# A change to a kernel

A Trainium2 kernel in raw Bass. Each change is traced through the code before it is run; then its result is given, and at the end why.

## The inputs

From the reference program:

~~~python
kernel_name = 'mk_seq_preln_d4_jaxref_r8_30f0a4'
~~~

The reference program's inputs, by name, type and shape:

~~~text
L0_attn_x: float32 [16, 256, 128]
L0_attn_gamma: float32 [128]
L0_attn_w_q: float32 [128, 1024]
L0_attn_w_kv: float32 [128, 2048]
L0_attn_null_kv: float32 [16, 4, 64]
L0_attn_q_scale: float32 [64]
L0_attn_k_scale: float32 [64]
L0_attn_w_out: float32 [1024, 128]
L0_ffn_w1: float32 [128, 512]
L0_ffn_b1: float32 [512]
L0_ffn_w2: float32 [512, 128]
L0_ffn_b2: float32 [128]
L1_attn_Wc_down: float32 [128, 64]
L1_attn_Wq_up: float32 [64, 128]
L1_attn_Wkv_up: float32 [64, 16]
L1_attn_Wc_proj: float32 [128, 128]
L1_ffn_w1_w: float32 [512, 128]
L1_ffn_w1_s: float32 [512]
L1_ffn_w2_w: float32 [512, 128]
L1_ffn_w2_s: float32 [512]
L1_ffn_h1_w: float32 [512, 512]
L1_ffn_h1_s: float32 [512]
L1_ffn_h2_w: float32 [512, 512]
L1_ffn_h2_s: float32 [512]
L1_ffn_w3_w: float32 [128, 512]
L1_ffn_w3_s: float32 [128]
L2_attn_W_qkv: float32 [128, 3072]
L2_attn_b_qkv: float32 [3072]
L2_attn_W_out: float32 [1024, 128]
L2_attn_b_out: float32 [128]
L2_ffn_gate_w: float32 [8, 128]
L2_ffn_gate_b: float32 [8]
L2_ffn_w1: float32 [8, 512, 128]
L2_ffn_b1: float32 [8, 512]
L2_ffn_w2: float32 [8, 128, 512]
L2_ffn_b2: float32 [8, 128]
L3_attn_w_in: float32 [384, 128]
L3_attn_b_in: float32 [384]
L3_attn_w_out: float32 [128, 128]
L3_attn_b_out: float32 [128]
L3_ffn_W_r: float32 [128, 128]
L3_ffn_W_k: float32 [128, 128]
L3_ffn_W_v: float32 [128, 128]
L3_ffn_mu_r: float32 [128]
L3_ffn_mu_k: float32 [128]
~~~

## The kernel

This version passes the check below. Parts that the changes do not touch are left out, as marked.

~~~python
from contextlib import ExitStack
import numpy as np
import concourse.bass as bass
from concourse import mybir
ALU = mybir.AluOpType
ACT = mybir.ActivationFunctionType
F32 = mybir.dt.float32
F32R = mybir.dt.float32r
BF16 = mybir.dt.bfloat16
X = mybir.AxisListType.X
NSEQ = 16
NT = 2 * NSEQ
# ... lines 13 to 23 left out
class Port:
    def __init__(self, eng, own):
        self.e, self.seen, self.own, self.n = eng, {}, own, 0
    def wait_ge(self, sem, n):
        if n > self.seen.get(id(sem), 0):
            self.seen[id(sem)] = n
            self.e.wait_ge(sem, n)
# ... lines 31 to 36 left out
class Psum:
    def __init__(self, banks, full, out):
        self.banks, self.full, self.out = banks, full, out
        self.n, self.turn, self.table = [0] * 8, {}, {}
    def take(self, pe, ring, *name):
        k = self.turn.get(ring, 0)
        self.turn[ring] = k + 1
        b = ring[k % len(ring)]
        pe.wait_ge(self.out[b], self.n[b])
        self.n[b] += 1
        self.table[name] = (b, self.n[b])
        return self.banks[b]
# ... lines 49 to 53 left out
    def read(self, *name):
        b, n = self.table[name]
        return self.out[b], n
    def full_of(self, *name):
        return self.full[self.table[name][0]]
# ... lines 59 to 71 left out
        tick += 1
    return out
def places(order, key):
    at = {}
    for w in order:
        k = key(*w)
        if k is not None:
            at[k] = len(at) + 1
    return at
class Wide:
    def __init__(self, K, s, kind, loads=()):
        self.K, self.s, self.kind = K, s, kind
# ... lines 84 to 93 stand in the diff
            items.append((16 * b, 0, "prep", (b,), last))
            for u in range(4):
                items.append((16 * b + first + 4 * u, 1, "unit", (b, u), unit))
        self.order = ticks(items + [(at, 3, "load", (ld,), ld.parts) for at, ld in loads])
        sb = K.scratch
        self.zT = [sb(f"zT{s}_{i}", [128, 512], F32R) for i in range(3)]
        self.QH, self.QL, self.KH, self.KL = (
            [sb(f"{n}{s}_{i}", [128, 2, 256], F32R) for i in range(4)] for n in ("QH", "QL", "KH", "KL"))
        self.MT = [sb(f"MT{s}_{i}", [128, 256], F32R) for i in range(2)]
        self.KB = sb(f"KB{s}", [128, 8, 256] if kind == 0 else [128, 2, 128], F32R)
        self.OT = [sb(f"OT{s}_{i}", [128, 2, 256], F32) for i in range(2)]
        self.z = [sb(f"z{s}_{i}", [128, 2, 128], F32) for i in range(4 if kind == 0 else 2)]
        self.V = [sb(f"V{s}_{i}", [128, 2, 4, 65], F32) for i in range(4)]
        self.w = 384 if self.causal else 512
        self.P = [sb(f"P{s}_{i}", [128, self.w], F32) for i in range(6)]
        self.O = [sb(f"O{s}_{i}", [128, 2, 256], F32) for i in range(3)]
        self.rs = [sb(f"rs{s}_{i}", [128, 2, 2], F32) for i in range(2)]
        self.hi_in, self.ones, self.op, self.z_hi, self.kb_in = (
            K.sem(f"{n}{s}") for n in ("hi_in", "ones", "op", "z_hi", "kb_in"))
        if kind == 0:
            self.raw = [sb(f"raw{s}_{i}", [128, 512], F32) for i in range(6)]
            self.sqr = [sb(f"sqr{s}_{i}", [128, 512], F32) for i in range(3)]
            self.sm = [sb(f"sm{s}_{i}", [128, 64], F32) for i in range(4)]
            self.ss = [sb(f"ss{s}_{i}", [128, 48], F32) for i in range(4)]
            self.sn = [sb(f"sn{s}_{i}", [128, 64], F32) for i in range(2)]
            self.pn = [sb(f"pn{s}_{i}", [128, 2, 96], F32R) for i in range(2)]
            self.pnT = [sb(f"pnT{s}_{i}", [96, 256], F32R) for i in range(2)]
            self.nvs = sb(f"nvs{s}", [96, 2, 1040], F32R)
            self.on = sb(f"on{s}", [128, 128], F32R)
            self.sqs, self.unitq, self.nul, self.pnull, self.rec, self.m_sm, self.nvs_in, self.snl = (
                K.sem(f"{n}{s}") for n in ("sqs", "unitq", "nul", "pnull", "rec", "m_sm", "nvs_in", "snl"))
        else:
            self.beff = sb(f"beff{s}", [1, 128], F32)
            self.bo = sb(f"bo{s}", [1, 128], F32)
# ... lines 128 to 134 stand in the diff
        if self.kind == 0:
            self.nvs_at = self.K.chunks(self.nvs_in, 3)
        self.kb_at = self.K.chunks(self.kb_in, 5 if self.kind == 0 else 1)
    def zi(self, b, i):
        return self.K.nb[self.s] + (4 * b + 2 + i if self.kind == 0 else 2 * b + i)
    def part(self, name, k):
        n = k - self.tk.get(name, 99)
        return n if 0 <= n < {"qk": 2, "turn": 2, "mx": 2, "st": 2, "pv": 2}.get(name, 1) else None
    def half(self, h):
        return slice(64 * (h % 2), 64 * (h % 2) + 64), h // 2
    def pe(self, pe):
# ... lines 146 to 153 left out
        K = self.K
        ps = K.ps.take(pe, self.G, "beff")
# ... lines 156 to 160 left out
    def tok3(self, ps, b, o):
        K, z = self.K, self.zT[b % 3]
        for i in range(2):
            c = slice(128 * i, 128 * i + 128)
            p = K.mm3(ps[:, 256 * i:256 * i + 256], (z[:, c], z[:, 256 + 128 * i:384 + 128 * i]), K.W(K.wA, o, 256))
        return p
    def pe_prep(self, pe, b, k):
        K, s, z = self.K, self.s, self.z[(2 * b + 1 if self.kind == 0 else b) % len(self.z)]
# ... lines 169 to 175 left out
        if k == self.sn_at:
# ... lines 177 to 179 left out
            for i in range(2):
                c, d = slice(128 * i, 128 * i + 128), slice(256 + 128 * i, 384 + 128 * i)
# ... lines 182 to 184 left out
    def pe_unit(self, pe, b, u, k):
        K, s, g, kind = self.K, self.s, 4 * b + u, self.kind
        zT, QH, QL, KH, KL = self.zT[b % 3], self.QH[g % 4], self.QL[g % 4], self.KH[g % 4], self.KL[g % 4]
        n = self.part("qk", k)
        if n is not None:
            ps = K.ps.take(pe, self.G, "qk", s, g, n)
            pe.wait_ge(*K.ps.read("zT", s, b))
            K.weights(pe, "a0")
            self.tok3(ps, b, 1024 * n + 256 * u).then_inc(K.ps.full_of("qk", s, g, n), 1)
        n = self.part("turn", k)
        if n is not None:
            ps = K.ps.take(pe, self.G, "qkT", s, g, n)
            if kind == 0:
                pe.wait_ge(self.unitq, 2 * g + n + 1)
                raw = self.raw[(2 * g + n) % 6]
                for pr in range(2):
                    for i in range(2):
                        p = K.tr(ps[:, 256 * pr + 128 * i:256 * pr + 128 * i + 128],
                                 raw[:, 256 * i + 128 * pr:256 * i + 128 * pr + 128])
            else:
                pe.wait_ge(*K.ps.read("zT", s, b))
                K.weights(pe, "a2")
                for pr in range(2):
                    p = K.mm3(ps[:, 256 * pr:256 * pr + 256], K.W(K.wA, 1024 * n + 256 * u + 128 * pr, 128),
                              (zT[:, 0:256], zT[:, 256:512]))
            p.then_inc(K.ps.full_of("qkT", s, g, n), 1)
        if self.part("v", k) is not None:
            ps = K.ps.take(pe, self.G, "v", s, g)
# ... lines 213 to 233 stand in the diff
            if kind == 0:
                pe.wait_ge(self.m_sm, g + 1)
            else:
                for h in range(4):
                    pe.wait_ge(*K.ps.read("mx", s, g, h))
            for i in range(2):
                p = K.tr(ps[:, 128 * i:128 * i + 128], fv(nm[:, i, :]))
            if kind == 0:
                pe.wait_ge(self.pnull, g + 1)
                for i in range(2):
                    p = K.tr(ps[0:96, 256 + 128 * i:384 + 128 * i], fv(self.pn[g % 2][:, i, :]))
# ... lines 245 to 251 stand in the diff
        if self.part("OT", k) is not None:
            ps = K.ps.take(pe, self.G, "OT", s, g)
            O = self.O[g % 3]
            for pr in range(2):
                pe.wait_ge(*K.ps.read("pv", s, g, pr))
                for i in range(2):
                    p = K.tr(ps[:, 256 * pr + 128 * i:256 * pr + 128 * i + 128], O[:, i, 128 * pr:128 * pr + 128])
            p.then_inc(K.ps.full_of("OT", s, g), 1)
        if self.part("out", k) is not None:
            y = K.ps.take(pe, self.AC, *self.y(b)) if u == 0 else K.ps.ap(*self.y(b))
            pe.wait_ge(*K.ps.read("OT", s, g))
            if u == 0 and kind == 2:
                pe.wait_ge(self.one_in, 1)
                pe.wait_ge(*K.ps.read("beff"))
                for i in range(2):
                    K.acc(y[:, 128 * i:128 * i + 128], self.one[:, :], self.beff[:, :], start=i == 0)
            for i in range(2):
                for pr in range(2):
                    p = K.acc(y[:, 128 * i:128 * i + 128], self.OT[g % 2][:, pr, 128 * i:128 * i + 128],
# ... lines 271 to 282 stand in the diff
                K.acc(ps[par][:, w * pr:w * pr + w], QH[r, pr, 0:128] if n else QH[r, pr, 128:256], KH[r, pr, 0:w])
        for pr in range(2):
            for par in range(2):
# ... lines 286 to 302 stand in the diff
            for n in range(4):
                for par in range(2):
                    r = slice(64 * par, 64 * par + 64)
                    kb = self.KB[r, 2 * u + pr, ks] if kind == 0 else self.KB[r, pr, :]
                    l, m = ((KH[r, pr, ks], QH[r, pr, q:256]), (KL[r, pr, ks], QH[r, pr, q:256]),
# ... lines 308 to 317 stand in the diff
                K.acc(pv[:, 130 * qt:130 * qt + 130], self.pnT[g % 2][:, 128 * qt:128 * qt + 128],
                      self.nvs[:, 0, 260 * u + 130 * pr:260 * u + 130 * pr + 130], start=qt == 0)
        pe.wait_ge(*K.ps.read("v", s, g))
        pe.wait_ge(self.ones, 4)
        for par in range(2):
            h = 2 * pr + par
            pe.wait_ge(*K.ps.read("st", s, g, h))
            PP = self.P[(4 * g + h) % 6]
            for qt in range(2):
                blocks = [(0, 128 * qt)]
                if not self.causal:
                    blocks.append((1, 256 + 128 * qt))
                elif qt == 1:
                    blocks.append((1, 256))
                o = pv[:, 130 * qt + 65 * par:130 * qt + 65 * par + 65]
                for n, (kt, c) in enumerate(blocks):
                    p = K.acc(o, PP[:, c:c + 128], V[:, kt, h, :], start=kind == 2 and n == 0 and qt == 0 and par == 0)
        p.then_inc(K.ps.full_of("pv", s, g, pr), 1)
    def out_done(self, g):
        if g % 4 == 3:
            return self.K.ps.filled(*self.y(g // 4))
        return self.op, 3 * (g // 4) + g % 4 + 1
# ... lines 340 to 350 left out
    def act_kb(self, ac):
        K, kind, e = self.K, self.kind, ac.e
        for c in range(5 if kind == 0 else 1):
            n = self.kb_at + c
            K.staged(ac, n)
            if kind == 2:
                o, i = self.KB[:, :, :].rearrange("p a c -> p (a c)"), K.stg[n % 2][:, 0:256]
            elif c < 4:
                o, i = self.KB[:, 2 * c:2 * c + 2, :].rearrange("p a c -> p (a c)"), K.stg[n % 2][:, :]
            else:
                o, i = self.on[:, :], K.stg[n % 2][:, 0:128]
            e.activation(o, i, ACT.Copy).then_inc(self.kb_in, 1)
    def act_prep(self, ac, b, k):
        K, s, e = self.K, self.s, ac.e
# ... lines 365 to 374 left out
        if k == self.sn_at:
            if b >= 2:
                ac.wait_ge(self.snl, 4 * (b - 2) + 4)
# ... lines 378 to 380 left out
    def act_unit(self, ac, b, u, k):
        K, s, g, e, kind = self.K, self.s, 4 * b + u, ac.e, self.kind
        n = self.part("qk", k)
        if n is not None:
            at = 2 * g + n
            if at >= 6:
                ac.wait_ge(*K.ps.filled("qkT", s, (at - 6) // 2, (at - 6) % 2))
            if at >= 3:
                ac.wait_ge(self.sqs, at - 2)
            ac.wait_ge(*K.ps.filled("qk", s, g, n))
            e.activation(self.sqr[at % 3][:, :], K.ps.ap("qk", s, g, n)[:, :], ACT.Square)
            e.activation(self.raw[at % 6][:, :], K.ps.ap("qk", s, g, n)[:, :], ACT.Copy).then_inc(
                K.ps.out_of("qk", s, g, n), 1)
        n = self.part("turn", k)
        if n is not None:
            if g >= 4:
                ac.wait_ge(*K.ps.filled("st", s, g - 4, 3))
            hi, ps = (self.KH if n else self.QH)[g % 4], K.ps.ap("qkT", s, g, n)
            ac.wait_ge(*K.ps.filled("qkT", s, g, n))
# ... lines 400 to 403 left out
            else:
                for pr in range(2):
                    i = e.activation(hi[:, pr, :], ps[:, 256 * pr:256 * pr + 256], ACT.Identity,
                                     bias=K.pc("a2_bk" if n else "a2_bq", 2 * u + pr))
            i.then_inc(self.hi_in, 1)
        if self.part("v", k) is not None:
            if g >= 4:
                ac.wait_ge(*K.ps.filled("pv", s, g - 4, 1))
# ... lines 412 to 415 left out
        if kind == 0 and k == self.tk["mx"] + 2:
            sm = self.sm[g % 4]
            if g >= 4:
                ac.wait_ge(self.pnull, g - 3)
            ac.wait_ge(self.nul, g + 1)
            e.activation(sm[:, 32:48], sm[:, 16:32], ACT.Exp).then_inc(self.rec, 1)
        if self.part("mT", k) is not None:
            ps = K.ps.ap("mT", s, g)
            if g >= 2:
                ac.wait_ge(*K.ps.filled("pv" if kind == 0 else "st", s, g - 2, 1 if kind == 0 else 3))
            ac.wait_ge(*K.ps.filled("mT", s, g))
            i = e.activation(self.MT[g % 2][:, :], ps[:, 0:256], ACT.Copy)
            if kind == 0:
                i = e.activation(self.pnT[g % 2][:, :], ps[0:96, 256:512], ACT.Copy)
            i.then_inc(K.ps.out_of("mT", s, g), 1)
        n = self.part("st", k)
        if n is not None:
            for h in (2 * n, 2 * n + 1):
                at = 4 * g + h
                if at >= 6:
                    ac.wait_ge(*K.ps.filled("pv", s, (at - 6) // 4, (at - 6) % 4 // 2))
                ac.wait_ge(*K.ps.filled("st", s, g, h))
                e.activation(self.P[at % 6][:, :], K.ps.ap("st", s, g, h)[:, 0:self.w], ACT.Exp, bias=0.0,
                             scale=1.0 if kind == 0 else 0.125).then_inc(K.ps.out_of("st", s, g, h), 1)
        if self.part("OT", k) is not None:
            if g >= 2:
                ac.wait_ge(*self.out_done(g - 2))
            ac.wait_ge(*K.ps.filled("OT", s, g))
            e.activation(self.OT[g % 2][:, :, :].rearrange("p a c -> p (a c)"), K.ps.ap("OT", s, g)[:, :],
                         ACT.Copy).then_inc(K.ps.out_of("OT", s, g), 1)
    def dve(self, dv):
        K, e = self.K, dv.e
# ... lines 448 to 463 left out
        K, s, e = self.K, self.s, dv.e
# ... lines 465 to 493 left out
    def dve_unit(self, dv, b, u, k):
        K, s, g, e, kind = self.K, self.s, 4 * b + u, dv.e, self.kind
        n = self.part("qk", k - 1)
        if n is not None:
            at = 2 * g + n
            dv.wait_ge(*K.ps.read("qk", s, g, n))
            e.tensor_reduce(self.ss[g % 4][:, 8 * n:8 * n + 8], self.sqr[at % 3][:, :].rearrange("p (a c) -> p a c", c=64),
                            X, ALU.add).then_inc(self.sqs, 1)
        n = self.part("turn", k)
        if n is not None:
            ps = K.ps.ap("qkT", s, g, n)
            hi, lo = (self.KH if n else self.QH)[g % 4], (self.KL if n else self.QL)[g % 4]
            dv.wait_ge(self.hi_in, 2 * g + n + 1)
# ... lines 507 to 510 left out
            else:
                for pr in range(2):
                    i = e.scalar_tensor_tensor(lo[:, pr, :], ps[:, 256 * pr:256 * pr + 256],
                                               K.pc("a2_bk" if n else "a2_bq", 2 * u + pr), fv(hi[:, pr, :]), ALU.add,
                                               ALU.subtract)
            i.then_inc(K.ps.out_of("qkT", s, g, n), 1)
        if kind == 0 and k == self.tk["mx"] - 1:
            self.dve_null(dv, b, u)
        n = self.part("mx", k)
        if n is not None:
            if kind == 0:
                self.dve_mx0(dv, g, n)
            else:
                nm = K.nm[g % 2]
                if g >= 2:
                    dv.wait_ge(*K.ps.filled("mT", s, g - 2))
                dv.wait_ge(K.nm_in, 2)
                for par in range(2):
                    ps = K.ps.ap("mx", s, g, 2 * n + par)
                    dv.wait_ge(*K.ps.filled("mx", s, g, 2 * n + par))
                    e.tensor_reduce(nm[:, :, 64 * par + n], ps[:, :].rearrange("p (t c) -> p t c", t=2), X, ALU.max,
                                    negate=True).then_inc(K.ps.out_of("mx", s, g, 2 * n + par), 1)
        n = self.part("pv", k)
        if n is not None:
            self.dve_pv(dv, g, n)
        if self.part("out", k) is not None and u == 3:
# ... lines 537 to 539 left out
    def dve_mx0(self, dv, g, n):
        K, s, e, sm = self.K, self.s, dv.e, self.sm[g % 4]
        w, o = (128, 0) if n else (256, 4)
        for par in range(2):
            ps = K.ps.ap("mx", s, g, 2 * n + par)
            dv.wait_ge(*K.ps.filled("mx", s, g, 2 * n + par))
            e.tensor_reduce(sm[:, o + 2 * par:o + 2 * par + 2], ps[:, 0:2 * w].rearrange("p (a c) -> p a c", a=2), X,
                            ALU.max, negate=True).then_inc(K.ps.out_of("mx", s, g, 2 * n + par), 1)
# ... lines 548 to 550 left out
        for j in range(4):
            dv.wait_ge(*K.ps.read("mx", s, g, j))
        if g >= 2:
            dv.wait_ge(*K.ps.filled("mT", s, g - 2))
        dv.wait_ge(K.nm_in, 2)
        dv.wait_ge(self.snl, g + 1)
        v = nm[:, :, :].rearrange("p t (r c) -> p t r c", r=2)[:, :, :, 0:2]
        e.tensor_tensor(v, sm[:, 0:8].rearrange("p (t r a) -> p t r a", t=2, r=2),
                        sm[:, 8:16].rearrange("p (t r a) -> p t r a", t=2, r=2), ALU.min).then_inc(self.m_sm, 1)
        dv.wait_ge(self.m_sm, g + 1)
        sn = sm[:, 16:32].rearrange("p (t r a n) -> p t r a n", t=2, r=2, a=2)
        for t in range(2):
            i = e.tensor_tensor(sn[:, t], sn[:, t],
                                fv(nm[:, t, :]).rearrange("p (r c) -> p r c", r=2)[:, :, 0:2].unsqueeze(3).to_broadcast(
                                    [128, 2, 2, 2]), ALU.add)
        i.then_inc(self.nul, 1)
    def dve_nvs(self, dv):
        K, e, v = self.K, dv.e, self.nvs
        for n, (a, b) in enumerate(((0, 512), (512, 1024), (1024, 1040))):
# ... lines 570 to 576 left out
            e.tensor_tensor(v[64:96, 0, a:b], s[64:96, 0:b - a], fv(v[64:96, 1, a:b]), ALU.subtract).then_inc(
                self.nvs_in, 1)
    def dve_pv(self, dv, g, pair):
        K, s, e = self.K, self.s, dv.e
        rs, O = self.rs[pair], self.O[g % 3]
        if g >= 3:
            dv.wait_ge(*K.ps.filled("OT", s, g - 3))
        dv.wait_ge(*K.ps.filled("pv", s, g, pair))
        v = K.ps.ap("pv", s, g, pair)[:, 0:260].rearrange("p (a c) -> p a c", c=65)
        n = dv.step(e.reciprocal(rs[:, :, :].rearrange("p t h -> p (t h)"), v[:, :, 64]))
        dv.after(n)
        e.tensor_tensor(O[:, :, 128 * pair:128 * pair + 128].rearrange("p t (h c) -> p t h c", c=64),
                        v[:, :, 0:64].rearrange("p (t h) c -> p t h c", t=2),
                        rs[:, :, :].unsqueeze(3).to_broadcast([128, 2, 2, 64]), ALU.mult).then_inc(
            K.ps.out_of("pv", s, g, pair), 1)
    def dve_null(self, dv, b, u):
        K, s, g, e, ss, sm = self.K, self.s, 4 * b + u, dv.e, self.ss[(4 * b + u) % 4], self.sm[(4 * b + u) % 4]
        rq = ss[:, 32:40].rearrange("p (t a r) -> p t r a", t=2, a=2).unsqueeze(4)
# ... lines 595 to 599 left out
        dv.wait_ge(self.unitq, 2 * g + 1)
        if g >= 4:
            dv.wait_ge(self.rec, g - 3)
        for t in range(2):
            d = dv.step(e.tensor_tensor(sn[:, t], snr[:, t], rq[:, t].to_broadcast([128, 2, 2, 2]), ALU.mult))
# ... lines 605 to 608 left out
        e.tensor_reduce(sm[:, 8:16], sm[:, 16:32].rearrange("p (a n) -> p a n", n=2), X, ALU.max, negate=True).then_inc(
            self.snl, 1)
    def pool(self, po):
        K, s, e = self.K, self.s, po.e
# ... lines 613 to 629 left out
            elif name == "load":
                a[0].pool(po, k)
    def pool_unit(self, po, g, k):
        K, s, e, ss = self.K, self.s, po.e, self.ss[g % 4]
        if k == 3:
            po.wait_ge(self.sqs, 2 * g + 2)
            d = po.step(e.tensor_scalar(ss[:, 16:32], ss[:, 0:16], 1e-24, None, ALU.max, ALU.bypass))
            po.after(d)
            d = po.step(e.tensor_tensor(ss[:, 32:48], ss[:, 16:32], K.nhalf[:, 0:16], ALU.pow))
            po.after(d)
            for n in range(2):
                raw = self.raw[(2 * g + n) % 6][:, :].rearrange("p (a c) -> p a c", c=64)
                r = ss[:, 32 + 8 * n:40 + 8 * n].unsqueeze(2).to_broadcast([128, 8, 64])
                e.tensor_tensor(raw, raw, r, ALU.mult).then_inc(self.unitq, 1)
        if k == self.tk["mx"] + 3:
            sm, pn = self.sm[g % 4], self.pn[g % 2]
            po.wait_ge(self.rec, g + 1)
            if g >= 2:
                po.wait_ge(*K.ps.filled("mT", s, g - 2))
            po.wait_ge(K.pn_in, 2)
            s6 = sm[:, 32:48].rearrange("p (t a) -> p t a", t=2)
            d = po.step(e.tensor_copy(pn[:, :, 0:8], s6))
            e.tensor_copy(pn[:, :, 64:72], s6)
            po.after(d)
            e.tensor_tensor(pn[:, :, 32:40], s6, fv(pn[:, :, 0:8]), ALU.subtract).then_inc(self.pnull, 1)
    def sp(self, sp):
        K, s = self.K, self.s
        K.stage_free(sp, s)
# ... lines 658 to 670 left out
class Narrow:
    def __init__(self, K, s, kind, loads=()):
        self.K, self.s, self.kind = K, s, kind
        if kind == 1:
            self.tk = {"zT": 5, "lt": 8, "raw": 11, "kz": 14}
            first = 14
        else:
            self.tk = {"zT": 5, "raw": 8, "v": 9}
            first = 11
        items = []
        for b in range(NSEQ):
            items.append((8 * b, 0, "prep", (b,), max(self.tk.values()) + 1))
# ... lines 683 to 694 left out
        self.P = [sb(f"P{s}_{i}", [128, 384], F32) for i in range(12)]
        self.Ts = [sb(f"Ts{s}_{i}", [128, 256], F32) for i in range(3)]
        self.O = [sb(f"O{s}_{i}", [128, 2, 128], F32) for i in range(3)]
        self.OT = [sb(f"OT{s}_{i}", [128, 256], F32) for i in range(2)]
        self.rs = [sb(f"rs{s}_{i}", [128, 8], F32) for i in range(2)]
        self.V = [sb(f"V{s}_{i}", [128, 2, 32 if kind == 1 else 168], F32) for i in range(4)]
        self.z_hi, self.clear, self.hi_in, self.qk8 = (K.sem(f"{n}{s}") for n in ("z_hi", "clear", "hi_in", "qk8"))
        self.v_in = K.sem(f"v_in{s}")
        if kind == 1:
            self.lt = [sb(f"lt{s}_{i}", [128, 512], F32R) for i in range(2)]
            self.l_hi = K.sem(f"l_hi{s}")
        else:
            self.row = sb(f"row{s}", [1, 640], F32)
            self.row_in, self.one_in = K.sem(f"row_in{s}"), K.sem(f"one_in{s}")
        K.end_scratch()
        self.scale = 8 ** -0.5
    M, S, G = (0, 1, 2), (3, 4, 5), (6, 7)
# ... lines 712 to 726 left out
        K = self.K
        ps = K.ps.take(pe, self.G, "beff3")
# ... lines 729 to 732 left out
    def pe_prep(self, pe, b, k):
        K, s, kind, zT, tk = self.K, self.s, self.kind, self.zT[b % 2], self.tk
        if k == tk["zT"]:
# ... lines 736 to 740 left out
        if kind == 1 and k == tk["lt"]:
# ... lines 742 to 746 left out
        if kind == 1 and k == tk["raw"]:
# ... lines 748 to 754 left out
        if kind == 1 and k == tk["kz"]:
            self.pe_turn(pe, b, self.ka[b % 3][:, :, :, :], "kz", s, b)
        if kind == 3 and k == tk["raw"]:
# ... lines 758 to 762 left out
            for i in range(2):
                K.acc(ps[:, 256 * i:256 * i + 256], self.row[:, 512:640], self.row[:, 0:256], start=i == 0)
            for i in range(2):
                hi, lo, w = zT[:, 128 * i:128 * i + 128], zT[:, 256 + 128 * i:384 + 128 * i], K.W(K.wS, 0, 256)
                K.acc(ps[:, 256 * i:256 * i + 256], hi, w[0])
                K.acc(ps[:, 256 * i:256 * i + 256], lo, w[0])
                p = K.acc(ps[:, 256 * i:256 * i + 256], hi, w[1])
            p.then_inc(K.ps.full_of("raw", s, b), 1)
        if kind == 3 and k == tk["v"]:
# ... lines 772 to 777 left out
        K = self.K
        ps = K.ps.take(pe, self.G, *name)
# ... lines 780 to 784 left out
    def pe_unit(self, pe, b, u, k):
        K, s, kind, g = self.K, self.s, self.kind, 4 * b + u
# ... lines 787 to 792 left out
        if k in (3, 4):
            n = k - 3
            ps = [K.ps.take(pe, self.M, "mx", s, g, 2 * n + i) for i in range(2)]
            pe.wait_ge(*K.ps.read("kz", s, at))
            pe.wait_ge(*K.ps.read("qT", s, g))
            pe.wait_ge(K.masks_in, 2)
# ... lines 799 to 803 left out
            for q, c in ((slice(128, 256), slice(0, 256)), (slice(0, 128), slice(256, 384))):
                for i in range(2):
                    r = slice(64 * n + 32 * i, 64 * n + 32 * i + 32)
                    p = K.acc(ps[i][:, c], qT[r, q], kz[r, 0:c.stop - c.start])
                    if c.start == 256:
                        p.then_inc(K.ps.full_of("mx", s, g, 2 * n + i), 1)
        if k == 7:
            for h in range(4):
                pe.wait_ge(*K.ps.read("mx", s, g, h))
            self.pe_turn(pe, b, qa[:, :, 4 * u:4 * u + 4, :], "q2", s, g)
        if k in (10, 11):
# ... lines 815 to 817 left out
            for i in range(2):
                if kind == 1:
                    gd = ps[i][:, :].rearrange("p (a c) -> p a c", c=256)[:, :, 0:128]
# ... lines 821 to 823 left out
            for kt, q, c in ((0, 0, 0), (1, 128, 256)):
                for i in range(2):
                    r = slice(64 * n + 32 * i, 64 * n + 32 * i + 32)
                    p = K.acc(ps[i][:, c:c + 256 - q], kz[r, 128 * kt:128 * kt + 128], q2[r, q:256])
                    if kt == 1:
                        p.then_inc(K.ps.full_of("st", s, g, 2 * n + i), 1)
        if k == 15:
            V = self.V[b % 4]
            pv = K.ps.take(pe, self.G, "pv", s, g)
            pe.wait_ge(*((self.v_in, b + 1) if kind == 1 else K.ps.read("v", s, b)))
            for kt in range(2):
                for h in range(4):
                    if kt == 0:
                        pe.wait_ge(*K.ps.read("st", s, g, h))
                    P, o = self.P[(4 * g + h) % 12], 0 if kind == 1 else 9 * (4 * u + h)
                    p = K.acc(pv[32 * h:32 * h + 32, 128 * kt:256], V[:, kt, o:o + 32],
                              P[:, 256:384] if kt else P[:, 0:256], start=kt == 0)
            p.then_inc(K.ps.full_of("pv", s, g), 1)
        if k == 18:
            ps = K.ps.take(pe, self.G, "pT", s, g)
            pe.wait_ge(*K.ps.read("pv", s, g))
# ... lines 845 to 847 left out
    def pe_final(self, pe, b, k):
        K, s = self.K, self.s
        if k == 0:
# ... lines 851 to 855 left out
            p.then_inc(K.ps.full_of("OT", s, b), 1)
        if k == 3:
            ps = K.ps.take(pe, self.G, *self.y(b))
            pe.wait_ge(*K.ps.read("OT", s, b))
# ... lines 860 to 881 left out
        ps = self.K.ps.ap("raw", self.s, b)
# ... lines 883 to 888 left out
    def act_prep(self, ac, b, k):
        K, s, kind, e, tk = self.K, self.s, self.kind, ac.e, self.tk
# ... lines 891 to 900 left out
        if k == tk["raw"]:
# ... lines 902 to 909 left out
            i.then_inc(self.hi_in, 1)
            if kind == 1:
                if b >= 4:
                    ac.wait_ge(*K.ps.filled("pv", s, 4 * (b - 4) + 3))
# ... lines 914 to 916 left out
        if kind == 1 and k == tk["kz"]:
            if b >= 4:
                ac.wait_ge(*K.ps.filled("st", s, 4 * (b - 4) + 3, 3))
            self.act_turn(ac, self.kz[b % 4], "kz", s, b)
        if kind == 3 and k == tk["v"]:
            if b >= 4:
                ac.wait_ge(*K.ps.filled("pv", s, 4 * (b - 4) + 3))
# ... lines 924 to 931 left out
    def act_unit(self, ac, b, u, k):
        K, s, g, e = self.K, self.s, 4 * b + u, ac.e
        if k == 0:
            if self.kind == 3:
                if g >= 8:
                    ac.wait_ge(*K.ps.filled("st", s, g - 8, 3))
                self.act_turn(ac, self.kz[g % 8], "kz", s, g)
            if g >= 4:
                ac.wait_ge(*K.ps.filled("mx", s, g - 4, 3))
            self.act_turn(ac, self.qT[g % 4], "qT", s, g)
        if k == 7:
            if g >= 4:
                ac.wait_ge(*K.ps.filled("st", s, g - 4, 3))
            self.act_turn(ac, self.q2[g % 4], "q2", s, g)
        if k in (10, 11):
            for h in (2 * k - 20, 2 * k - 19):
                if g >= 3:
                    ac.wait_ge(*K.ps.filled("pv", s, g - 3))
                ac.wait_ge(*K.ps.filled("st", s, g, h))
                e.activation(self.P[(4 * g + h) % 12][:, :], K.ps.ap("st", s, g, h)[:, 0:384], ACT.Exp, bias=0.0,
                             scale=self.scale).then_inc(K.ps.out_of("st", s, g, h), 1)
# ... lines 953 to 962 left out
        K, e = self.K, dv.e
# ... lines 964 to 979 left out
    def dve_prep(self, dv, b, k):
        K, s, kind, e, tk = self.K, self.s, self.kind, dv.e, self.tk
# ... lines 982 to 1001 left out
        if k == tk["raw"]:
            rq, rk = self.raw(b)
            qa, ka = self.qa[b % 3], self.ka[b % 3]
            dv.wait_ge(self.hi_in, b + 1)
# ... lines 1006 to 1012 left out
    def dve_unit(self, dv, b, u, k):
        K, s, g, e = self.K, self.s, 4 * b + u, dv.e
        if k in (3, 4):
            for h in (2 * k - 6, 2 * k - 5):
                ps, nm = K.ps.ap("mx", s, g, h), self.qa[b % 3][:, :, 4 * u + h, 24:25]
                dv.wait_ge(*K.ps.filled("mx", s, g, h))
                e.tensor_reduce(nm[:, 1], ps[:, 0:256], X, ALU.max, negate=True)
                e.tensor_reduce(nm[:, 0], ps[:, 256:384], X, ALU.max, negate=True).then_inc(K.ps.out_of("mx", s, g, h), 1)
        if k == 18:
# ... lines 1022 to 1026 left out
            if b >= 3 and u == 0:
                dv.wait_ge(*K.ps.filled("OT", s, b - 3))
# ... lines 1029 to 1033 left out
        K, e = self.K, dv.e
# ... lines 1035 to 1038 left out
    def pool(self, po):
        K, s, kind, e = self.K, self.s, self.kind, po.e
# ... lines 1041 to 1054 left out
        for name, a, k in self.order:
            if name == "prep":
# ... lines 1057 to 1060 left out
                if k == self.tk["raw"]:
                    qa, ka = self.qa[b % 3], self.ka[b % 3]
                    po.wait_ge(self.clear, len(self.V) + len(self.qa) + len(self.ka))
                    po.wait_ge(self.hi_in, b + 1)
# ... lines 1065 to 1076 left out
class Ffn:
    G = (0, 1, 2, 3, 4, 5, 6, 7)
    def base(self, K, s, items, loads):
        self.K, self.s = K, s
# ... lines 1081 to 1085 left out
        self.z_hi, self.y_in = K.sem(f"z_hi{s}"), K.sem(f"y_in{s}")
# ... lines 1087 to 1135 left out
        K, s = self.K, self.s
# ... lines 1137 to 1148 left out
        K, s = self.K, self.s
        ps = K.ps.take(pe, self.G, "zT", s, g)
# ... lines 1151 to 1155 left out
        K, s = self.K, self.s
# ... lines 1157 to 1161 left out
        K, s, zT = self.K, self.s, self.zT[g % 3]
# ... lines 1163 to 1166 left out
        K = self.K
        ps = K.ps.take(pe, self.G, *self.y(g))
# ... lines 1169 to 1172 left out
        K = self.K
# ... lines 1174 to 1176 left out
    def hidden_buffers(self, K, s, nhr):
        self.hf = [K.scratch(f"hf{s}_{i}", [128, 512], F32) for i in range(6)]
        self.hr = [K.scratch(f"hr{s}_{i}", [128, 2, 2, 512], F32R) for i in range(nhr)]
        self.h_hi, self.h_lo_v, self.h_lo_p = (K.sem(f"{n}{s}") for n in ("h_hi", "h_lo_v", "h_lo_p"))
# ... lines 1181 to 1213 left out
        K = self.K
# ... lines 1215 to 1220 left out
    def __init__(self, K, s, loads=()):
# ... lines 1222 to 1226 left out
        K, s, z = self.K, self.s, self.zT[g % 3]
# ... lines 1228 to 1242 left out
        K, s, e = self.K, self.s, ac.e
# ... lines 1244 to 1261 left out
        K, s = self.K, self.s
# ... lines 1263 to 1274 left out
class Ffn1(Ffn):
    def __init__(self, K, s, loads=()):
        self.base(K, s, [(12 * g, 0, "group", (g,), 20) for g in range(8)], loads)
        self.hidden_buffers(K, s, 5)
        self.gate = K.sem(f"gate{s}")
# ... lines 1280 to 1290 left out
        K, s, z = self.K, self.s, self.zT[g % 3]
# ... lines 1292 to 1315 left out
        K, s, e = self.K, self.s, ac.e
# ... lines 1317 to 1349 left out
        K, s, e = self.K, self.s, dv.e
# ... lines 1351 to 1372 left out
class Ffn2(Ffn):
    def __init__(self, K, s, loads=()):
# ... lines 1375 to 1378 left out
        self.acc = [K.scratch(f"ac{s}_{i}", [128, 512], F32) for i in range(2)]
        self.gs = [K.scratch(f"g{s}_{i}", [128, 3, 32], F32) for i in range(2)]
        self.e_sum, self.e_mul, self.e_first, self.g_out = (K.sem(f"{n}{s}") for n in ("e_sum", "e_mul", "e_1", "g_out"))
# ... lines 1382 to 1388 left out
        K, s, z = self.K, self.s, self.zT[g % 3]
# ... lines 1390 to 1405 left out
    def pe_expert(self, pe, g, x, k):
        K, s, z = self.K, self.s, self.zT[g % 3]
        wb, o = self.w(x)
        a = 8 * g + x
        if k == 0:
# ... lines 1411 to 1413 left out
            K.acc(ps[:, :], self.selb[:, x, :], self.gT[g % 2], start=True).then_inc(K.ps.full_of("pm", s, g, x), 1)
# ... lines 1415 to 1430 left out
        K, s, e = self.K, self.s, ac.e
# ... lines 1432 to 1451 left out
    def dve_group(self, dv, g, k):
        K, s, e = self.K, self.s, dv.e
# ... lines 1454 to 1457 left out
        G = self.gs[g % 2]
        if k == 3:
# ... lines 1460 to 1478 left out
            e.tensor_tensor(l4, c4, mcv.unsqueeze(2).to_broadcast([128, 4, 8]), ALU.is_ge).then_inc(self.g_out, 1)
# ... lines 1480 to 1486 left out
        K, s, e = self.K, self.s, dv.e
# ... lines 1488 to 1504 left out
    def pool_expert(self, po, g, x, k):
        K, s, e = self.K, self.s, po.e
# ... lines 1507 to 1509 left out
        if k == 5 and x > 0:
            acc = self.acc[g % 2]
# ... lines 1512 to 1515 left out
            e.tensor_tensor(acc[:, :], acc[:, :], self.yb[a % 3][:, :], ALU.add).then_inc(self.e_sum, 1)
class Ffn3(Ffn):
    def __init__(self, K, s, loads=()):
# ... lines 1519 to 1528 left out
        self.zero, self.prev, self.mix, self.split, self.k_split = (
            K.sem(f"{n}{s}") for n in ("zero", "prev", "mix", "split", "k_split"))
        self.mixes = places(self.order, lambda name, a, k: (a[0], k - 3) if name == "group" and k in (3, 4) else None)
    def pe_group(self, pe, g, k):
        K, s = self.K, self.s
# ... lines 1534 to 1554 left out
        K, s, e = self.K, self.s, ac.e
# ... lines 1556 to 1572 left out
        K, s, e = self.K, self.s, dv.e
# ... lines 1574 to 1611 left out
        K, s, e = self.K, self.s, po.e
# ... lines 1613 to 1627 left out
        K = self.K
# ... lines 1629 to 1632 left out
    def __init__(self, K, name, dst, o, src, dve=False, slow=False):
        self.K, self.name, self.dst, self.o, self.src = K, name, dst, o, src
        n = -(-src.shape[1] // 512)
        self.by_dve = [dve and c % 2 == 1 for c in range(n)]
        self.part = [[c] for c in range(n)] if slow else [list(range(c, min(c + 2, n))) for c in range(0, n, 2)]
# ... lines 1638 to 1640 left out
        K = self.K
# ... lines 1642 to 1663 left out
        K, n, (a, b) = self.K, self.no[c], self.cols(c)
# ... lines 1665 to 1678 left out
        self.K, self.src, self.parts = K, src, 1
# ... lines 1680 to 1690 left out
class Core:
    def __init__(self, nc, ctx, t, out):
# ... lines 1693 to 1696 left out
        sem = self.sem
# ... lines 1698 to 1703 left out
        self.par = sb("par", [128, NPC])
        self.ident = sb("ident", [128, 128])
        self.identb = sb("identb", [128, 128], BF16)
        self.eb = sb("eb", [8, 16, 128], BF16)
        self.mk = sb("mk", [128, 9, 128], BF16)
# ... lines 1709 to 1714 left out
        self.ps = Psum([ctx.enter_context(nc.psum_tensor(f"ps{i}", [128, 512], F32)) for i in range(8)],
                       [sem(f"full{i}") for i in range(8)], [sem(f"out{i}") for i in range(8)])
        self.own = {n: sem(f"own_{n}") for n in ("pe", "act", "dve", "pool", "sp")}
        self.par_in, self.ident_in, self.masks_in = (sem(n) for n in ("par_in", "id_in", "masks_in"))
        self.qs8_in, self.nm_in = (sem(n) for n in ("qs8_in", "nm_in"))
        self.om_in, self.selb_in, self.stored, self.pn_in = (sem(n) for n in ("om_in", "selb_in", "stored", "pn_in"))
        self.mv, self.rstd, self.zs = (sem(n) for n in ("mv", "rstd", "zs"))
        self.x_in = [sem(f"x_in{i}") for i in range(4)]
        self.a0_in = [sem(f"a0_in{i}") for i in range(6)]
        self.wo_in, self.wn_in = sem("wo_in"), sem("wn_in")
        self.a0_hi, self.a0_lo_v, self.a0_lo_p = (sem(n) for n in ("a0_hi", "a0_lo_v", "a0_lo_p"))
        self.c_in = {n: sem(f"{n}_in") for n in ("mkd", "nk", "blk", "wqT")}
        self.nk_sq, self.nk_max, self.nk_pow, self.nk_zero, self.nk_unit = (
            sem(n) for n in ("nk_sq", "nk_max", "nk_pow", "nk_zero", "nk_unit"))
        self.stg_in = [sem(f"stg_in{i}") for i in range(2)]
        self.w_hi, self.w_lo_v, self.w_lo_p = (sem(n) for n in ("w_hi", "w_lo_v", "w_lo_p"))
# ... lines 1731 to 1753 left out
        for st in self.stages:
# ... lines 1755 to 1766 left out
    def chunks(self, sem, n):
        at = len(self.freed)
        for c in range(n):
            self.freed.append((sem, c + 1))
            self.hi_of.append(0)
        return at
    def sem(self, name):
        return self.ctx.enter_context(self.nc.semaphore(name))
# ... lines 1775 to 1783 left out
    def weights(self, port, name):
        for sem, n in self.loaded[name]:
            port.wait_ge(sem, n)
        if name == "a0":
            port.wait_ge(*self.ps.read("nq"))
    def stage_free(self, port, s):
        if s == 0:
            self.weights(port, "a0")
            port.wait_ge(self.masks_in, 2)
# ... lines 1793 to 1804 left out
    def acc(self, o, l, r, start=False):
        return self.te.matmul(o, l, r, start=start, stop=True, skip_group_check=True)
# ... lines 1807 to 1830 left out
    def pre_sp(self, sp):
# ... lines 1832 to 1839 left out
        e.dma_start(FW[:, 640:1792], t["mk"]).then_inc(c_in["mkd"], 16)
# ... lines 1841 to 1856 left out
    def pre_dve(self, dv):
# ... lines 1858 to 1862 left out
        e.tensor_copy(self.identb[:, :], self.ident[:, :]).then_inc(self.masks_in, 1)
        dv.wait_ge(c_in["mkd"], 16)
        e.tensor_copy(self.mk[:, :, :].rearrange("p a b -> p (a b)"), FW[:, 640:1792]).then_inc(self.masks_in, 1)
# ... lines 1866 to 1893 left out
        ps = self.ps.take(pe, (0,), "nk2")
# ... lines 1895 to 1897 left out
        ps = self.ps.take(pe, (1,), "nq")
# ... lines 1899 to 1928 left out
        K = Core(nc, ctx, t, out)
# ... lines 1930 to 1966 left out
def lay_out(i):
# ... lines 1968 to 1976 left out
    pv = {
# ... lines 1978 to 1993 left out
    par = np.zeros((128, NPC), f)
# ... lines 1995 to 1999 left out
    mk = np.zeros((128, 9, 128))
# ... lines 2001 to 2072 left out
~~~

## The check

Each version is built for the chip and then run in the instruction-level simulator with its race detector on. The run must end, and the outputs must be finite and agree with the reference within bounds. A version can fail by a data race, a semaphore race, a deadlock, NaN or inf, wrong values, a read of memory that it has not written, or a refusal by the build. The simulator fills memory that was never written with NaN and refuses most reads of bytes that still belong to an earlier tile.

## Change 1, to the kernel above

~~~diff
--- before.py
+++ after.py
@@ -84,10 +84,11 @@
         self.causal = kind == 0
         if kind == 0:
             first, last, unit = 8, 9, 24
-            self.tk = {"qk": 0, "turn": 6, "v": 8, "mx": 9, "mT": 14, "st": 16, "pv": 18, "OT": 21, "out": 23}
+            self.tk = {"qk": 0, "turn": 6, "mx": 9, "v": 12, "mT": 15, "st": 17, "pv": 19, "OT": 22, "out": 23}
         else:
             first, last, unit = 6, 5, 16
-            self.tk = {"turn": 0, "v": 2, "mx": 3, "mT": 6, "st": 8, "pv": 10, "OT": 13, "out": 15}
+            self.tk = {"turn": 0, "v": 2, "mx": 4, "mT": 6, "st": 8, "pv": 10, "OT": 13, "out": 15}
+        self.apart = (self.tk["st"] - self.tk["mx"]) // 4
         self.zT_at, self.sn_at = (6, 8) if kind == 0 else (4, 99)
         items = []
         for b in range(NSEQ):
@@ -128,7 +129,7 @@
             self.one = sb(f"one{s}", [1, 128], F32)
             self.bo_in, self.one_in = (K.sem(f"{n}{s}") for n in ("bo_in", "one_in"))
         K.end_scratch()
-    G, PV, AC = (0, 1, 2, 3, 4), (5, 6), (7,)
+    G, AC = (0, 1, 2, 3, 4, 5, 6), (7,)
     def y(self, b):
         return "y", self.s, b
     def number(self):
@@ -213,21 +214,8 @@
             pe.wait_ge(*K.ps.read("zT", s, b))
             self.tok3(ps, b, 2048 + 256 * u).then_inc(K.ps.full_of("v", s, g), 1)
         n = self.part("mx", k)
-        if n is not None:
-            pe.wait_ge(self.hi_in, 2 * g + 2)
-            if kind == 0:
-                pe.wait_ge(self.kb_in, 5)
-                pe.wait_ge(K.masks_in, 2)
-                self.pe_mx0(pe, g, u, n, QH, KH)
-            else:
-                ps = [K.ps.take(pe, self.G, "mx", s, g, 2 * n + par) for par in range(2)]
-                for qt in range(2):
-                    for par in range(2):
-                        r = slice(64 * par, 64 * par + 64)
-                        p = K.acc(ps[par][:, 256 * qt:256 * qt + 256], QH[r, n, 128 * qt:128 * qt + 128], KH[r, n, :],
-                                  start=qt == 0)
-                        if qt == 1:
-                            p.then_inc(K.ps.full_of("mx", s, g, 2 * n + par), 1)
+        if n is not None and g < self.apart:
+            self.pe_scores(pe, n, None, g)
         if self.part("mT", k) is not None:
             ps = K.ps.take(pe, self.G, "mT", s, g)
             nm = K.nm[g % 2]
@@ -245,7 +233,7 @@
             p.then_inc(K.ps.full_of("mT", s, g), 1)
         n = self.part("st", k)
         if n is not None:
-            self.pe_st(pe, g, u, n, QH, QL, KH, KL)
+            self.pe_scores(pe, n, g, g + self.apart if g + self.apart < 4 * NSEQ else None)
         n = self.part("pv", k)
         if n is not None:
             self.pe_pv(pe, g, u, n)
@@ -271,12 +259,38 @@
                               K.wO[:, 256 * u + 128 * pr:256 * u + 128 * pr + 128],
                               start=kind == 0 and u == 0 and i == 0 and pr == 0)
             p.then_inc(self.op if u < 3 else K.ps.full_of(*self.y(b)), 1)
-    def pe_mx0(self, pe, g, u, n, QH, KH):
-        K, s, KB, w = self.K, self.s, self.KB, 128 if n else 256
-        ps = [K.ps.take(pe, self.G, "mx", s, g, 2 * n + par) for par in range(2)]
-        for par in range(2):
-            o = ps[par][:, 0:2 * w].rearrange("p (a c) -> p a c", a=2)[:, :, w - 128:w]
+    def pe_scores(self, pe, n, g_st, g_mx):
+        K, s = self.K, self.s
+        st = mx = ()
+        if g_st is not None:
+            st = [K.ps.take(pe, self.G, "st", s, g_st, 2 * n + par) for par in range(2)]
+        if g_mx is not None:
+            mx = [K.ps.take(pe, self.G, "mx", s, g_mx, 2 * n + par) for par in range(2)]
+        if self.kind == 0:
+            self.pe_masks(pe, st, mx, n)
+        if st:
+            pe.wait_ge(*K.ps.read("mT", s, g_st))
+            pe.wait_ge(*K.ps.read("qkT", s, g_st, 1))
+            pe.wait_ge(self.kb_in, 5 if self.kind == 0 else 1)
+            self.pe_st(st, g_st, n)
+        if mx:
+            pe.wait_ge(self.hi_in, 2 * g_mx + 2)
+            if self.kind == 0:
+                pe.wait_ge(self.kb_in, 5)
+                self.pe_mx0(mx, g_mx, n)
+            else:
+                self.pe_mx2(mx, g_mx, n)
+    def pe_masks(self, pe, st, mx, n):
+        K, w = self.K, 128 if n else 256
+        pe.wait_ge(K.masks_in, 2)
+        for ps in st:
+            o = ps[:, :].rearrange("p (a c) -> p a c", c=256)[:, :, 0:128]
+            K.acc(o, K.identb[:, :], K.mk[:, 2, :].unsqueeze(1).to_broadcast([128, 2, 128]), start=True)
+        for ps in mx:
+            o = ps[:, 0:2 * w].rearrange("p (a c) -> p a c", a=2)[:, :, w - 128:w]
             K.acc(o, K.identb[:, :], K.mk[:, 0, :].unsqueeze(1).to_broadcast([128, 2, 128]), start=True)
+    def pe_mx0(self, ps, g, n):
+        K, KB, QH, KH, u, w = self.K, self.KB, self.QH[g % 4], self.KH[g % 4], g % 4, 128 if n else 256
         for pr in range(2):
             for par in range(2):
                 r = slice(64 * par, 64 * par + 64)
@@ -286,17 +300,19 @@
                 r = slice(64 * par, 64 * par + 64)
                 p = K.acc(ps[par][:, w * pr:w * pr + w], self.on[r, :], KB[r, 2 * u + pr, 0:w])
                 if pr == 1:
-                    p.then_inc(K.ps.full_of("mx", s, g, 2 * n + par), 1)
-    def pe_st(self, pe, g, u, pr, QH, QL, KH, KL):
-        K, s, kind, MT = self.K, self.s, self.kind, self.MT[g % 2]
-        ps = [K.ps.take(pe, self.G, "st", s, g, 2 * pr + par) for par in range(2)]
-        pe.wait_ge(*K.ps.read("mT", s, g))
-        pe.wait_ge(*K.ps.read("qkT", s, g, 1))
-        pe.wait_ge(self.kb_in, 5 if kind == 0 else 1)
-        if kind == 0:
+                    p.then_inc(K.ps.full_of("mx", self.s, g, 2 * n + par), 1)
+    def pe_mx2(self, ps, g, pr):
+        K, QH, KH = self.K, self.QH[g % 4], self.KH[g % 4]
+        for qt in range(2):
             for par in range(2):
-                gd = ps[par][:, :].rearrange("p (a c) -> p a c", c=256)[:, :, 0:128]
-                K.acc(gd, K.identb[:, :], K.mk[:, 2, :].unsqueeze(1).to_broadcast([128, 2, 128]), start=True)
+                r = slice(64 * par, 64 * par + 64)
+                p = K.acc(ps[par][:, 256 * qt:256 * qt + 256], QH[r, pr, 128 * qt:128 * qt + 128], KH[r, pr, :],
+                          start=qt == 0)
+                if qt == 1:
+                    p.then_inc(K.ps.full_of("mx", self.s, g, 2 * pr + par), 1)
+    def pe_st(self, ps, g, pr):
+        K, kind, u, MT = self.K, self.kind, g % 4, self.MT[g % 2]
+        QH, QL, KH, KL = self.QH[g % 4], self.QL[g % 4], self.KH[g % 4], self.KL[g % 4]
         q0 = 128 if self.causal else 0
         for kt, q, c in ((0, 0, 0), (1, q0, 256)):
             ks = slice(128 * kt, 128 * kt + 128)
@@ -308,10 +324,10 @@
                             (KH[r, pr, ks], QL[r, pr, q:256]), (kb, MT[r, q:256]))[n]
                     p = K.acc(ps[par][:, c:c + 256 - q], l, m, start=kind == 2 and kt == 0 and n == 0)
                     if kt == 1 and n == 3:
-                        p.then_inc(K.ps.full_of("st", s, g, 2 * pr + par), 1)
+                        p.then_inc(K.ps.full_of("st", self.s, g, 2 * pr + par), 1)
     def pe_pv(self, pe, g, u, pr):
         K, s, kind, V = self.K, self.s, self.kind, self.V[g % 4]
-        pv = K.ps.take(pe, self.PV, "pv", s, g, pr)
+        pv = K.ps.take(pe, self.G, "pv", s, g, pr)
         if kind == 0:
             pe.wait_ge(self.nvs_in, 3)
             for qt in range(2):
~~~

### Trace

1. Hunks in order.
 - `tk` for kind 0 moves "v" 8→12, "mT" 14→15, "st" 16→17, "pv" 18→19, "OT" 21→22. Kind 2 moves "mx" 3→4. `apart` is new.
 - The `PV` ring goes away and `G` grows to banks 0–6. "y" keeps bank 7.
 - The "mx" part of `pe_unit` issues only for `g < self.apart`; the "st" part calls `pe_scores` for st of g and mx of g + apart.
 - `pe_mx0`, the new `pe_mx2` and `pe_st` get their banks from outside; `pe_masks` issues both mask matmuls first.
 - "pv" is taken from `G`.

2. Does the pairing hit the right tick? Units start 4 ticks apart (`16 * b + first + 4 * u`). Kind 0: apart = (17-9)//4 = 2, so st of g at 4g+17 meets mx of g+2 at 4(g+2)+9 = 4g+17. Kind 2: apart = 1, 4g+8 = 4(g+1)+4. Both have two parts, so n agrees.

3. Is every mx issued exactly once? Kind 0: g = 0, 1 through the `None` call; st of 0 gives mx 2, st of 61 gives mx 63, st of 62 and 63 pass `None`. Kind 2: g = 0 alone, then st 0 gives mx 1, up to st 62 giving mx 63. Complete.

4. Names and indices. `pe_mx0` rebinds K, KB, QH, KH, u, w with `u = g % 4`, which is the old u since g = 4b+u; this matters because the caller's u belongs to g_st. `pe_st` rebinds QH, QL, KH, KL, MT, u from its own g. The increments use `self.s`. `pe_mx2` matches the removed block with pr for n. No loose name in the printed lines. Another user of `PV` could only stand in lines left out.

5. Which waits went with the removed blocks? mx had `hi_in` 2g+2, `kb_in` 5 and `masks_in` 2; `pe_scores` has `hi_in` with g_mx, `kb_in` 5, and `pe_masks` the masks. st had "mT", "qkT" 1 and `kb_in`; all stand before `self.pe_st`. Masks now run ahead of "mT", but need only the bank (waited for in `take`), `identb` and `mk` (both under `masks_in`).

6. Accumulation bits. Four groups are open at once, in four different banks, since four successive takes from a ring of seven are distinct. In an st bank the mask with `start=True` writes columns 0:128 and 256:384; the Trainium skill's PSUM page says such a matmul clears the bits of the whole bank for the quadrants written. The later matmul over 0:256 adds on 0:128 and overwrites 128:256. For mx with w = 256 the mask sits at 128:256 and 384:512; with w = 128 at 0:128 and 128:256. Each bank has exactly one start. Kind 2 keeps `start=qt == 0` on columns 0:256, then 256:512 overwrites. For pv in a G bank, the one start (`start=qt == 0` in kind 0) clears any previous occupant's bits and 0:260 is all written, which is what DVE reads.

7. Can the single ring deadlock in kind 0? Steady takes over ticks 4g+17..20, units ascending: st0a, st0b, mx0a, mx0b (g+2), qk1 (g+4) | OT(g-1), st1a, st1b, mx1a, mx1b, turn0(g+3) | pv0(g), mT(g+1), turn1(g+3) | pv1(g), v(g+2), qk0(g+5). That is 17; each waits for the one seven back.
 - st0a waits turn0(g+2); st0b pv0(g-1); mx0a mT(g); mx0b turn1(g+2); qk1 pv1(g-1). All filled earlier.
 - OT(g-1) waits v(g+1); st1a qk0(g+4); st1b st0a(g); mx1a st0b(g); mx1b mx0a(g+2); turn0(g+3) mx0b(g+2).
 - st0a's release is ACT's Exp, which waits for pv of (4g-6)//4 = g-2; h = 2, 3 wait for pv0(g-1), from tick 4g+15.
 - pv0(g) waits qk1(g+4); mT(g+1) OT(g-1); turn1(g+3) st1a; pv1 st1b; v mx1a; qk0 mx1b. DVE frees mx before it waits for anything of the same unit's later work; mT filled of g, wanted at its n = 1, was issued at tick 4g+15.
 No release needs a later PE instruction.

8. Does the early position of mx inside a tick invert DVE or ACT order? Between g and g+2 lies only g+1 at k = 13, 14, which has no part on any engine. Prep takes (left out) shorten the distance by a bank or so; the releases in step 7 depend on earlier PE work, so a shorter distance adds waiting only.

9. Kind 2: st0a,b(g), mx0a,b(g+1), turn0(g+2), OT(g-1), st1a,b, mx1a,b, turn1(g+2), pv0(g), mT(g+1), v(g+2), pv1(g): 15. Seven back: mx1a,b(g), turn1(g+1), pv0(g-1), mT(g), v(g+1), pv1(g-1), st0a, st0b, mx0a, mx0b, turn0(g+2), OT(g-1), st1a, st1b. mx0b(g+1) needs DVE, whose `nm` wait is mT(g-1), long issued. turn0(g+2) needs ACT's `hi_in`, gated on st of g-2. OT(g-1) needs out of g-3. mT(g+1) itself waits for mx1(g+1), issued a tick before. Free of cycles.

10. Buffers read or written at new times. QH/KH of g are rewritten for g+4 after `filled("st", s, g - 4, 3)`, and mx of a unit still precedes its st on PE; MATMULs complete in program order by the Trainium skill's TensorE page. V[g%4] at k = 12 waits for pv(g-4,1), tick 4g+4. MT and pnT wait for pv(g-2,1), tick 4g+12, before mT at 4g+15. `nm` and `pn` wait for mT of g-2. O waits for OT of g-3, OT for `out_done(g - 2)`. P waits as in step 7.

11. Does the later "v" outlive zT[b%3]? The last v of b is at 16b+8+12+12 = 16b+32; zT of b+3 is written from 16b+54. The guard of that write is in lines left out; v was already the last reader (8 after qk 0, 1), so a guard on the last reader would still hold. That much is not shown.

12. Are the bank semaphores still ordered? `out[b]` now gets increments from ACT and DVE on banks 5 and 6, but each `take` waits for `self.n[b]` first, so one increment is outstanding per bank. This also keeps any two engines off one bank. `full[b]` is raised by PE only.

13. Weighing: no fault found. The riskiest new access is the pair of mask matmuls written ahead of the "mT" wait into shared banks; `pe.wait_ge(self.out[b], self.n[b])` closes it. What remains is the unprinted zT guard and prep takes. Forecast: the version should pass.

Verdict before the run: it passes the check (chance of passing: 86 in 100).

### Result

The version passed the check. It also gave the right result on a Trainium2 chip.

## Why change 1 passed

A near version produced NaN or inf:

~~~text
NonfiniteError: dt.float32@ps2_set:[[512, 128], [1, 384]]_acted has 7 nonfinite elements, 0.014241536458333334%
~~~

From that version to this one (the hunks that bear on the fault; 2 others are left out):

~~~diff
--- before.py
+++ after.py
@@ -267,6 +267,6 @@
         if g_mx is not None:
             mx = [K.ps.take(pe, self.G, "mx", s, g_mx, 2 * n + par) for par in range(2)]
-            if self.kind == 0:
-                self.pe_mask(pe, mx, n)
+        if self.kind == 0:
+            self.pe_masks(pe, st, mx, n)
         if st:
             pe.wait_ge(*K.ps.read("mT", s, g_st))
@@ -281,9 +281,12 @@
             else:
                 self.pe_mx2(mx, g_mx, n)
-    def pe_mask(self, pe, ps, n):
+    def pe_masks(self, pe, st, mx, n):
         K, w = self.K, 128 if n else 256
         pe.wait_ge(K.masks_in, 2)
-        for par in range(2):
-            o = ps[par][:, 0:2 * w].rearrange("p (a c) -> p a c", a=2)[:, :, w - 128:w]
+        for ps in st:
+            o = ps[:, :].rearrange("p (a c) -> p a c", c=256)[:, :, 0:128]
+            K.acc(o, K.identb[:, :], K.mk[:, 2, :].unsqueeze(1).to_broadcast([128, 2, 128]), start=True)
+        for ps in mx:
+            o = ps[:, 0:2 * w].rearrange("p (a c) -> p a c", a=2)[:, :, w - 128:w]
             K.acc(o, K.identb[:, :], K.mk[:, 0, :].unsqueeze(1).to_broadcast([128, 2, 128]), start=True)
     def pe_mx0(self, ps, g, n):
@@ -320,5 +323,5 @@
                     l, m = ((KH[r, pr, ks], QH[r, pr, q:256]), (KL[r, pr, ks], QH[r, pr, q:256]),
                             (KH[r, pr, ks], QL[r, pr, q:256]), (kb, MT[r, q:256]))[n]
-                    p = K.acc(ps[par][:, c:c + 256 - q], l, m, start=kt == 0 and n == 0)
+                    p = K.acc(ps[par][:, c:c + 256 - q], l, m, start=kind == 2 and kt == 0 and n == 0)
                     if kt == 1 and n == 3:
                         p.then_inc(K.ps.full_of("st", self.s, g, 2 * pr + par), 1)
@@ -655,11 +658,4 @@
                 r = ss[:, 32 + 8 * n:40 + 8 * n].unsqueeze(2).to_broadcast([128, 8, 64])
                 e.tensor_tensor(raw, raw, r, ALU.mult).then_inc(self.unitq, 1)
-        n = self.part("st", k)
-        if n is not None:
-            for h in (2 * n, 2 * n + 1):
-                P = self.P[(4 * g + h) % 6][:, :].rearrange("p (a c) -> p a c", c=128)[:, 0:3:2, :]
-                po.wait_ge(*K.ps.read("st", s, g, h))
-                e.affine_select(P, P, [[0, 2], [1, 128]], ALU.is_ge, 0.0, base=0,
-                                channel_multiplier=-1).then_inc(self.masked, 1)
         if k == self.tk["mx"] + 3:
             sm, pn = self.sm[g % 4], self.pn[g % 2]
~~~

The easiest break was dropping the causal mask while two score groups share one call. `pe_masks` writes `K.mk[:, 2, :]` into columns 0:128 and 256:384 of each st bank with `start=True`. `pe_st` then uses `start=kind == 2 and kt == 0 and n == 0`, so in kind 0 nothing clears those bits and the scores add onto the mask before ACT's `ACT.Exp`.

The near version had no st mask. It ran Exp on raw scores, then zeroed the future keys in the same columns of `P` with `e.affine_select`. The row maximum comes from the masked mx scores, so a future key can score far above it, and Exp overflows before the select can remove it. The message fits: 7 of 128 × 384 = 49152 elements is 0.01424 percent, and 384 columns of bank `ps2` is the width `self.w` that Exp reads in kind 0. Narrow's Exp is also 384 wide, but its ring `S` is (3, 4, 5), so Wide is likely the source.

The rule comes from the message: a nonfinite ACT result fails, even if a later instruction would overwrite it. The values in `mk` are in left-out lines. Whether the near version's final output would be right on a chip was not run.

The trace in hindsight. The forecast was right. Step 6 decided it: mask columns, one start per bank, added before the group ends. It checked the sums but did not ask what Exp gives on unmasked future keys, which is what the near version broke.

Step 10 is too wide: "MT and pnT wait for pv(g-2,1)" is true in kind 0 only; in kind 2 `MT` waits for st of g-2, head 3, issued at tick 4g+1, also before its rewrite. Step 12 is too wide as well: the wait in `take` holds back PE only. Readers are held off an open group by `full`, and on a qkT bank, which ACT and DVE both read, `dv.wait_ge(self.hi_in, 2 * g + n + 1)` orders the two. The ring counts recount as 17 and 15.

Steps 7 to 9 assume ascending units in left-out `ticks` and leave prep takes uncounted; step 11 rests on a left-out guard. The pass settles these doubts for this run.

To carry over. When a causal mask moves relative to an exponential whose row maximum was taken over masked scores, check that the mask is in the scores before the Exp; zeroing afterwards leaves an overflow in between.
